# A change to a kernel

A Trainium2 kernel in raw Bass. Each change is traced through the code before it is run; then its result is given, and at the end why.

## The inputs

From the reference program:

~~~python
kernel_name = 'mk_adj_resnorm_d4_adj_r2_6f4469'
~~~

The reference program's inputs, by name, type and shape:

~~~text
x: float32 [8, 1024, 128]
adj: int32 [8, 1024, 1024]
L0_gnn_W: float32 [256, 128]
L0_gnn_b: float32 [128]
L1_gnn_W: float32 [128, 128]
L1_gnn_b: float32 [128]
L1_gnn_a: float32 [256]
L2_gnn_W: float32 [128, 128]
L2_gnn_a: float32 [256, 1]
L3_gnn_att_W: float32 [128, 128]
L3_gnn_W0: float32 [128, 128]
L3_gnn_b0: float32 [128]
L3_gnn_W1: float32 [128, 128]
L3_gnn_b1: float32 [128]
~~~

## The kernel

This version passes the check below. Parts that the changes do not touch are left out, as marked.

~~~python
import concourse.bass as bass
from concourse import mybir
from contextlib import ExitStack
F32 = mybir.dt.float32
BF16 = mybir.dt.bfloat16
I32 = mybir.dt.int32
U32 = mybir.dt.uint32
U8 = mybir.dt.uint8
ALU = mybir.AluOpType
ACT = mybir.ActivationFunctionType
AX = mybir.AxisListType
P = 128
SAMPLES = 25
NEG_SLOPE = 0.2
EPS = 1e-5
GROUP = 4
TOP = 32
PARTS = 3
HALF = 4
RING = 4
LOWEST = -3.0e38
RSQRT_GUESS = float(0x5f3759df)
class Signal:
    def __init__(self, ctx, nc, name, per, unit=1, ahead=0):
        self.sem = ctx.enter_context(nc.semaphore(name))
        self.per, self.unit, self.ahead = per, unit, ahead
    def at(self, b, k):
        return b * (self.per * self.unit) + (k + self.ahead) * self.unit
    def raised_by(self, instruction):
        return instruction.then_inc(self.sem, self.unit)
class Steps:
    def __init__(self, eng):
        self.settle = eng.drain
    def done(self, instruction):
        pass
    def link(self, instruction):
        self.settle()
FEED = {0: (1, 2), 1: (1, 3), 2: (2, 0), 3: (2, 1)}
SIDE = {"layer 0": [("keys", 1, 1)],
# ... lines 40 to 47 left out
def exists(b, ahead, graphs, in_loop):
    return in_loop or b + ahead < graphs
def build_graph_layers(nc, x, adj, w0, b0, w1, b1, a1, w2, a2, watt, w3a, b3a, w3b, b3b, out):
    B, N, C = x.shape
    T = N // P
    PAIRS = T // 2
    G = N // GROUP
    GP = P // GROUP
    LOOPED = B - 2
# ... lines 57 to 61 left out
    with ExitStack() as ctx:
        def sb(name, shape, dt=F32):
            return ctx.enter_context(nc.sbuf_tensor(name, shape, dt))
        def ps(name, shape, dt=F32):
            return ctx.enter_context(nc.psum_tensor(name, shape, dt))
        def signal(name, per, unit=1, ahead=0):
            return Signal(ctx, nc, name, per, unit, ahead)
        ident = sb("ident", [P, P])
# ... lines 70 to 75 left out
        bias_parts = sb("bias_parts", [PARTS, 4, 1, P], BF16)
        ones_bf = sb("ones_bf", [PARTS, P], BF16)
        gat_w = [sb(f"gat_w{l}", [P, P]) for l in range(2)]
        gat_wt = [sb(f"gat_wt{l}", [P, P]) for l in range(2)]
        gat_a = [sb(f"gat_a{l}", [P, 2]) for l in range(2)]
        gat_srow = [sb(f"gat_srow{l}", [P, 2, P]) for l in range(2)]
        b1_row = sb("b1_row", [1, P])
        b1_col = sb("b1_col", [P, 1])
        score_bias = sb("score_bias", [P, 2])
        neg_score_bias = sb("neg_score_bias", [P, 2])
        watt_sb = sb("watt_sb", [P, P])
        w3_sb = [sb(f"w3_sb{l}", [P, P]) for l in range(2)]
        adj_in = sb("adj_in", [P, 2, N], I32)
        adj_bf = sb("adj_bf", [P, 2, N], BF16)
        adj_u8 = [sb(f"adj_u8{i}", [P, T, N], U8) for i in range(2)]
        adj_t = [sb(f"adj_t{i}", [P, T, N], BF16) for i in range(2)]
        degree = [sb(f"degree{i}", [P, T]) for i in range(2)]
        isolated = [sb(f"isolated{i}", [P, T]) for i in range(2)]
        connected = [sb(f"connected{i}", [P, T]) for i in range(2)]
        pool_floor = [sb(f"pool_floor{i}", [P, T]) for i in range(2)]
        keys = sb("keys", [P, 2, G])
        top_keys = sb("top_keys", [P, 2, TOP])
        top_int = sb("top_int", [P, 2, TOP], I32)
        top_base = sb("top_base", [P, 2, TOP], I32)
        top_bit = sb("top_bit", [P, GROUP, 2, TOP], I32)
# ... lines 101 to 105 left out
        rows = sb("rows", [P, T, SAMPLES], U32)
        gathered = sb("gathered", [P, RING, SAMPLES * C])
        pooled = sb("pooled", [P, T, C])
        xs = [sb(f"xs{i}", [P, T, C]) for i in range(2)]
        xt = sb("xt", [P, N])
        row_gain = sb("row_gain", [P, N])
        queries = row_gain
        work = sb("work", [P, 3, N])
        relu_part = work[:, 0, :].rearrange("p (t c) -> p t c", t=T)
        exp_part = work[:, 1, :].rearrange("p (t c) -> p t c", t=T)
        probs_t = sb("probs_t", [P, T, N])
        pooled_t = probs_t[:, 0, :]
        bias_rest = work[0:PARTS, 2, 0:4 * P].rearrange("p (b a c) -> p b a c", b=4, a=1)
        bias_part = work[0:PARTS, 2, 4 * P:6 * P].bitcast(BF16).rearrange("p (b a c) -> p b a c", b=4, a=1)
        gat_arep = [work[:, 0, l * 2 * P:(l + 1) * 2 * P].rearrange("p (h c) -> p h c", h=2) for l in range(2)]
        b1_rep = work[:, 1, 0:P]
        group_key_i = row_gain[:, 0:G].bitcast(I32)
        values = sb("values", [P, T, C + 1])
        head = xt[:, :].rearrange("p (t c) -> p t c", t=T)
        iso_row = sb("iso_row", [1, N])
        x_sum = sb("x_sum", [P, 2])
        value_sum = sb("value_sum", [1, C + 1])
        n_nodes = sb("n_nodes", [1, 1])
        top_score = sb("top_score", [P, 2])
        recip_diag = sb("recip_diag", [P, 2, P])
# ... lines 131 to 144 left out
        error = sb("error", [P, T])
        offset = sb("offset", [P, T])
        turn = ps("turn", [P, T, P], BF16)
        packed = ps("packed", [P, 2, G])
        big = ps("big", [P, 4 * 512])
        side = ps("side", [P, N])
        low, high = big[:, 0:N], big[:, N:2 * N]
        low_t = low.rearrange("p (t c) -> p t c", t=T)
        high_t = high.rearrange("p (t c) -> p t c", t=T)
        heads = big[:, :].rearrange("p (t c) -> p t c", t=T)
        side_t = side[:, :].rearrange("p (t c) -> p t c", t=T)
        halves = [slice(0, 512), slice(512, 1024)]
        weights = ctx.enter_context(nc.semaphore("weights"))
        consts = ctx.enter_context(nc.semaphore("consts"))
        reps_ready = ctx.enter_context(nc.semaphore("reps_ready"))
        setup_psum = ctx.enter_context(nc.semaphore("setup_psum"))
        setup_done = ctx.enter_context(nc.semaphore("setup_done"))
        adj_loaded = [signal(f"adj_loaded{i}", T // 2, 16) for i in range(2)]
        x_loaded = [signal(f"x_loaded{i}", 1, 8) for i in range(2)]
        out_stored = signal("out_stored", 1, 16, ahead=1)
        adj_converted = signal("adj_converted", T)
        adj_narrowed = signal("adj_narrowed", T)
        adj_turned = signal("adj_turned", T)
        adj_t_ready = signal("adj_t_ready", T)
        packed_ready = signal("packed_ready", PAIRS)
        packed_read = signal("packed_read", PAIRS)
        rows_ready = signal("rows_ready", PAIRS)
        rows_gathered = [signal(f"rows_gathered{i}", T // RING * SAMPLES, 16) for i in range(RING)]
        gathers_begun = ctx.enter_context(nc.semaphore("gathers_begun"))
        rows_pooled = signal("rows_pooled", T)
# ... lines 175 to 201 left out
        xw_psum = signal("xw_psum", 4)
        xw_ready = signal("xw_ready", 4)
        logits_psum = signal("logits_psum", T)
        row_max = signal("row_max", T)
        att_exp = signal("att_exp", T)
        att_masked = signal("att_masked", T)
        att_turned = signal("att_turned", T)
        att_t_ready = signal("att_t_ready", T)
        diag_ready = signal("diag_ready", T)
        att_heads = signal("att_heads", 4)
        att_tanh = signal("att_tanh", 4, ahead=1)
        block = ctx.enter_context(nc.Block())
        N_CONST = 7 + GROUP
        loads = [(w0_sb[:, :, :], w0.rearrange("(h p) o -> p h o", p=P)),
                 (gat_w[0][:, :], w1), (gat_w[1][:, :], w2),
                 (gat_a[0][:, :], a1.rearrange("(h p) -> p h", p=P)),
                 (gat_a[1][:, :], a2.rearrange("(h p) a -> p (h a)", p=P)),
                 (b1_row[:, :], b1.rearrange("(a c) -> a c", a=1)),
                 (b1_col[:, :], b1.rearrange("(p a) -> p a", a=1)),
                 (watt_sb[:, :], watt), (w3_sb[0][:, :], w3a), (w3_sb[1][:, :], w3b),
                 ] + [(bias_in[:, i, :, :], bias.rearrange("(a b c) -> a b c", a=1, b=1).to_broadcast([PARTS, 1, P]))
                      for i, bias in enumerate((b0, b1, b3a, b3b))]
        WEIGHTS_IN = 16 * len(loads)
        @block.sync
        def _(sp):
            def load_adj(b, t):
                if not (isinstance(b, int) and b == 0 and t < 2):
                    sp.wait_ge(adj_narrowed.sem, adj_narrowed.at(b, t - 1))
                adj_loaded[t % 2].raised_by(sp.dma_start(adj_in[:, t % 2, :], adj_tiles[b, t]))
            def load_x(b, slot):
                if not (isinstance(b, int) and b < 2):
                    sp.wait_ge(out_stored.sem, out_stored.at(b - 1, 0))
                sp.dma_start(xs[slot][:, :, :], x_tiles[b]).then_inc(x_loaded[slot].sem, 16)
            def graph(b, slot, in_loop):
                if exists(b, 1, B, in_loop):
                    load_x(b + 1, 1 - slot)
                    for t in range(6, T):
                        load_adj(b + 1, t)
                if exists(b, 2, B, in_loop):
                    for t in range(6):
                        load_adj(b + 2, t)
                sp.wait_ge(x_normed2.sem, x_normed2.at(b, 4))
                out_stored.raised_by(sp.dma_start(out_tiles[b], xs[slot][:, :, :]))
            sp.sem_inc(out_stored.sem, out_stored.unit)
            for t in range(2):
                load_adj(0, t)
            for dst, src in loads:
                with nc.allow_non_contiguous_dma(reason="small weights"):
                    sp.dma_start(dst, src).then_inc(weights, 16)
            for t in range(2, T):
                load_adj(0, t)
            load_x(0, 0)
            for t in range(6):
                load_adj(1, t)
            with sp.Fori(0, LOOPED // 2) as two:
                graph(two * 2, 0, True)
                graph(two * 2 + 1, 1, True)
            for b in range(LOOPED, B):
                graph(b, b % 2, False)
            sp.wait_ge(out_stored.sem, out_stored.at(B, 0))
        @block.gpsimd
        def _(pool):
            nc.gpsimd.memset(ident[:, :], 0.0).then_inc(consts, 1)
            nc.gpsimd.memset(pack_w[:, :], 0.0).then_inc(consts, 1)
            nc.gpsimd.memset(ones[:, :], 1.0).then_inc(consts, 1)
            nc.gpsimd.iota(group_key_i, pattern=[[-(1 << GROUP), G]], base=G << GROUP,
                           channel_multiplier=0).then_inc(consts, 1)
            pool.wait_ge(consts, 4)
            nc.gpsimd.affine_select(out=ident[:, :], in_=ident[:, :], compare_op=ALU.not_equal, fill=1.0,
                                    base=0, pattern=[[-1, P]], channel_multiplier=1).then_inc(consts, 1)
            for bit in range(GROUP):
                nc.gpsimd.affine_select(out=pack_w[:, :], in_=pack_w[:, :], compare_op=ALU.not_equal,
                                        fill=float(1 << bit), base=bit, pattern=[[GROUP, GP]],
                                        channel_multiplier=-1).then_inc(consts, 1)
                pool.wait_ge(consts, 6 + bit)
            nc.gpsimd.memset(value_sum[:, C:C + 1], float(N)).then_inc(consts, 1)
            nc.gpsimd.memset(n_nodes[:, :], float(N)).then_inc(consts, 1)
            def gather(b, t):
                if t % 2 == 0:
                    pool.wait_ge(rows_ready.sem, rows_ready.at(b, t // 2 + 1))
                if not (isinstance(b, int) and b == 0 and t < RING):
                    pool.wait_ge(rows_pooled.sem, rows_pooled.at(b, t - RING + 1))
                pool.sem_inc(gathers_begun, 1)
                for k in range(SAMPLES):
                    rows_gathered[t % RING].raised_by(pool.indirect_dma_start(
                        out=gathered[:, t % RING, k * C:(k + 1) * C], out_offset=None, in_=x_rows,
                        in_offset=bass.IndirectOffsetOnAxis(ap=rows[:, t, k:k + 1], axis=0),
                        bounds_check=B * N - 1, oob_is_err=False))
            for t in range(T):
                gather(0, t)
            with pool.Fori(1, B) as b:
                for t in range(T):
                    gather(b, t)
        @block.scalar
        def _(act):
            def convert(b, slot, pair):
                for t in (2 * pair, 2 * pair + 1):
                    act.wait_ge(adj_loaded[t % 2].sem, adj_loaded[t % 2].at(b, t // 2 + 1))
                    adj_converted.raised_by(nc.scalar.activation(
                        adj_bf[:, t % 2, :], adj_in[:, t % 2, :], ACT.Copy,
                        accum_out=degree[slot][:, t:t + 1]))
            def narrow(b, slot, pair, reused=False):
                if pair == 0 and reused:
                    act.wait_ge(att_masked.sem, att_masked.at(b - 2, T))
                for t in (2 * pair, 2 * pair + 1):
                    adj_narrowed.raised_by(nc.scalar.copy(adj_u8[slot][:, t, :], adj_in[:, t % 2, :]))
            def take_turned(b, slot, t):
                act.wait_ge(adj_turned.sem, adj_turned.at(b, t + 1))
                adj_t_ready.raised_by(nc.scalar.copy(adj_t[slot][:, :, t * P:(t + 1) * P], turn[:, :, :]))
            def feed(b, slot, layer, part, in_loop):
                ahead, pair = FEED[layer]
                if exists(b, ahead, B, in_loop):
                    if part == 0:
                        convert(b + ahead, (slot + ahead) % 2, pair)
                        if layer != 2:
                            narrow(b + ahead, (slot + ahead) % 2, pair)
                    else:
                        for t in (2 * pair, 2 * pair + 1):
                            take_turned(b + ahead, (slot + ahead) % 2, t)
            def take_xt(b, layer):
                if layer == 0 and not (isinstance(b, int) and b == 0):
                    act.wait_ge(x_normed.sem, x_normed.at(b, 0))
                for h in range(2):
                    act.wait_ge(x_turned.sem, x_turned.at(b, 2 * layer + h + 1))
                    xt_ready.raised_by(nc.scalar.activation(xt[:, halves[h]], low[:, halves[h]], ACT.Copy,
                                                            accum_out=x_sum[:, h:h + 1]))
            def norm_half(b, slot, layer):
                act.wait_ge(norm_scale.sem, norm_scale.at(b, layer + 1))
                for t in range(T // 2, T):
                    if layer == 3 and t == T - 1:
                        act.wait_ge(x_normed.sem, x_normed.at(b, 4))
                    last = nc.scalar.activation(xs[slot][:, t, :], xs[slot][:, t, :], ACT.Identity,
                                                scale=rstd[:, t:t + 1], bias=offset[:, t:t + 1])
                x_normed2.raised_by(last)
            def take_xw(b, step, src):
                for h in range(2):
                    tiles = slice(HALF * h, HALF * h + HALF)
                    act.wait_ge(xw_psum.sem, xw_psum.at(b, 2 * step + h + 1))
                    xw_ready.raised_by(nc.scalar.copy(values[:, tiles, 0:C], src[:, tiles, :]))
            def gat(b, slot, layer, in_loop):
                l = layer - 1
                take_xt(b, layer)
                act.wait_ge(row_psum.sem, row_psum.at(b, layer))
                act.wait_ge(shifts_ready.sem, shifts_ready.at(b, layer))
                nc.scalar.activation(col_gain[:, :], col_gap[:, :], ACT.Exp, scale=NEG_SLOPE - 1.0,
                                     bias=col_shift[:, 0:1])
                row_gain_ready.raised_by(nc.scalar.activation(row_gain[:, :], low, ACT.Exp, scale=1.0 - NEG_SLOPE,
                                                              bias=row_shift[:, 0:1]))
                value_gain_ready.raised_by(nc.scalar.activation(
                    values[:, :, C:C + 1].rearrange("p t a -> p (t a)"), col_gap[:, :], ACT.Exp))
                act.wait_ge(sum_psum.sem, sum_psum.at(b, layer))
                sum_ready.raised_by(nc.scalar.copy(value_sum[:, 0:C], side[0:1, 512:512 + C]))
                act.wait_ge(value_gain_ready.sem, value_gain_ready.at(b, layer))
                for t in range(T):
                    if t % HALF == 0:
                        act.wait_ge(z_psum.sem, z_psum.at(b, 2 * l + t // HALF + 1))
                    last = nc.scalar.activation(values[:, t, 0:C], high_t[:, t, :], ACT.Copy,
                                                scale=values[:, t, C:C + 1])
# ... lines 360 to 371 left out
            def graph(b, slot, in_loop):
                take_xt(b, 0)
                act.wait_ge(iso_turned.sem, iso_turned.at(b, 1))
                iso_ready.raised_by(nc.scalar.copy(iso_row[:, :], side[0:1, :]))
                for h in range(2):
                    act.wait_ge(pooled_turned.sem, pooled_turned.at(b, h + 1))
                    pooled_t_ready.raised_by(nc.scalar.copy(pooled_t[:, halves[h]], high[:, halves[h]]))
                feed(b, slot, 0, 0, in_loop)
                feed(b, slot, 0, 1, in_loop)
                norm_half(b, slot, 0)
                gat(b, slot, 1, in_loop)
                gat(b, slot, 2, in_loop)
                take_xt(b, 3)
                act.wait_ge(q_psum.sem, q_psum.at(b, 1))
                q_ready.raised_by(nc.scalar.mul(queries[:, :], high, float(C) ** -0.5))
                take_xw(b, 0, low_t)
                for t in range(T + 2):
                    if t < T:
                        act.wait_ge(row_max.sem, row_max.at(b, t + 1))
                        if t >= 3:
                            act.wait_ge(att_turned.sem, att_turned.at(b, t - 2))
                        att_exp.raised_by(nc.scalar.activation(work[:, t % 3, :], (low, high)[t % 2], ACT.Exp,
                                                               bias=neg_max[:, t:t + 1]))
                    if t >= 2:
                        act.wait_ge(att_turned.sem, att_turned.at(b, t - 1))
                        att_t_ready.raised_by(nc.scalar.copy(probs_t[:, :, (t - 2) * P:(t - 1) * P], side_t))
                if exists(b, 2, B, in_loop):
                    narrow(b + 2, slot, FEED[2][1], True)
                for h in range(2):
                    act.wait_ge(att_heads.sem, att_heads.at(b, h + 1))
                    att_tanh.raised_by(nc.scalar.activation(xt[:, halves[h]], low[:, halves[h]], ACT.Tanh))
                take_xw(b, 1, high_t)
                feed(b, slot, 3, 0, in_loop)
                act.wait_ge(att_tanh.sem, att_tanh.at(b, 2))
                act.wait_ge(xw_ready.sem, xw_ready.at(b, 4))
                for h in range(2):
                    tiles = slice(HALF * h, HALF * h + HALF)
                    act.wait_ge(att_heads.sem, att_heads.at(b, 2 + h + 1))
                    att_tanh.raised_by(nc.scalar.activation(head[:, tiles, :], low_t[:, tiles, :], ACT.Tanh))
                feed(b, slot, 3, 1, in_loop)
                norm_half(b, slot, 3)
            def first_feed(b, pair):
                convert(b, b, pair)
                for t in (2 * pair, 2 * pair + 1):
                    take_turned(b, b, t)
                narrow(b, b, pair)
            act.wait_ge(consts, N_CONST)
            att_tanh.raised_by(nc.scalar.copy(ident_bf[:, :], ident[:, :]))
            nc.scalar.copy(group_key[:, :], group_key_i).then_inc(setup_done, 1)
            first_feed(0, 0)
            act.wait_ge(setup_psum, 1)
            for l in range(2):
                nc.scalar.copy(gat_wt[l][:, :], side[:, l * P:(l + 1) * P])
            nc.scalar.copy(score_bias[:, 0:1], side[:, 256:257])
            nc.scalar.mul(neg_score_bias[:, 0:1], side[:, 256:257], -1.0)
            nc.scalar.mul(score_bias[:, 1:2], side[:, 256:257], 0.0)
            nc.scalar.mul(neg_score_bias[:, 1:2], side[:, 256:257], 0.0).then_inc(setup_done, 1)
            act.wait_ge(setup_psum, 2)
            for l in range(2):
                last = nc.scalar.copy(gat_srow[l][:, :, :], high[:, l * 2 * P:(l + 1) * 2 * P].rearrange(
                    "p (h c) -> p h c", h=2))
            last.then_inc(setup_done, 1)
            for b, pair in [(0, 1), (0, 2), (0, 3), (1, 0), (1, 1)]:
                first_feed(b, pair)
            with act.Fori(0, LOOPED // 2) as two:
                graph(two * 2, 0, True)
                graph(two * 2 + 1, 1, True)
            for b in range(LOOPED, B):
                graph(b, b % 2, False)
        @block.tensor
        def _(pe):
            def turn_adj(b, slot, t):
                pe.wait_ge(adj_converted.sem, adj_converted.at(b, t + 1))
                if not (isinstance(b, int) and b == 0 and t == 0):
                    pe.wait_ge(adj_t_ready.sem, adj_t_ready.at(b, t))
                for j in range(T):
                    last = nc.tensor.transpose(turn[:, j, :], adj_bf[:, t % 2, j * P:(j + 1) * P], ident_bf[:, :])
                adj_turned.raised_by(last)
            def pack(b, slot, pair):
                if not (isinstance(b, int) and b == 0 and pair == 0):
                    pe.wait_ge(packed_read.sem, packed_read.at(b, pair))
                for t in (2 * pair, 2 * pair + 1):
                    pe.wait_ge(adj_t_ready.sem, adj_t_ready.at(b, t + 1))
                    for j in range(T):
                        last = nc.tensor.matmul(packed[:, t % 2, j * GP:(j + 1) * GP],
                                                adj_t[slot][:, j, t * P:(t + 1) * P], pack_w[:, :],
                                                start=True, stop=True)
                packed_ready.raised_by(last)
            def feed_pair(b, slot, pair):
                turn_adj(b, slot, 2 * pair)
                turn_adj(b, slot, 2 * pair + 1)
                pack(b, slot, pair)
            def feed(b, slot, layer, in_loop):
                ahead, pair = FEED[layer]
                if exists(b, ahead, B, in_loop):
                    feed_pair(b + ahead, (slot + ahead) % 2, pair)
            def add_bias(dst, i):
                for h in range(2):
                    nc.tensor.matmul(dst[:, HALF * h:HALF * h + HALF, :], ones_bf[:, :],
                                     bias_parts[:, i, :, :].to_broadcast([PARTS, HALF, P]),
                                     start=True, stop=False, skip_group_check=True)
            def project(dst, w, tiles, biased):
                for t in tiles:
                    last = nc.tensor.matmul(dst[:, t, :], xt[:, t * P:(t + 1) * P], w, start=not biased,
                                            stop=True, skip_group_check=True)
                return last
            def turn_x(b, slot, layer):
                for h in range(2):
                    if layer:
                        half_normed = (x_normed, x_normed2)[h]
                        pe.wait_ge(half_normed.sem, half_normed.at(b, layer))
                    for t in range(HALF * h, HALF * h + HALF):
                        last = nc.tensor.transpose(low[:, t * P:(t + 1) * P], xs[slot][:, t, :], ident[:, :])
                    x_turned.raised_by(last)
# ... lines 486 to 529 left out
            def graph(b, slot, in_loop):
# ... lines 531 to 601 left out
                feed(b, slot, 3, in_loop)
            pe.wait_ge(consts, N_CONST)
            pe.wait_ge(setup_done, 1)
            feed_pair(0, 0, 0)
# ... lines 606 to 609 left out
            for h in range(2):
                last = nc.tensor.matmul(side[:, 256:257], b1_rep, gat_a[0][:, h:h + 1],
                                        start=(h == 0), stop=(h == 1))
            last.then_inc(setup_psum, 1)
            pe.wait_ge(setup_done, 2)
            for l in range(2):
                w = gat_w[0] if l == 0 else gat_wt[1]
                for h in range(2):
                    last = nc.tensor.matmul(high[:, (2 * l + h) * P:(2 * l + h + 1) * P], w[:, :],
                                            gat_arep[l][:, h, :], start=True, stop=True)
            last.then_inc(setup_psum, 1)
            pe.wait_ge(setup_done, 3)
            for b, pair in [(0, 1), (0, 2), (0, 3), (1, 0), (1, 1)]:
                feed_pair(b, b, pair)
            with pe.Fori(0, LOOPED // 2) as two:
                graph(two * 2, 0, True)
                graph(two * 2 + 1, 1, True)
            for b in range(LOOPED, B):
                graph(b, b % 2, False)
        @block.vector
        def _(dve):
            steps = Steps(dve)
            done, settle, link = steps.done, steps.settle, steps.link
            def bc(ap, shape):
                return ap.to_broadcast(shape)
            def top_32(dst, src):
                for k in range(0, TOP, 8):
                    if k:
                        for i in range(2):
                            done(nc.vector.match_replace(out=src[i], in_to_replace=dst[:, i, k - 8:k],
                                                         in_values=src[i], imm_value=0.0))
                        settle()
                    for i in range(2):
                        done(nc.vector.max(dst[:, i, k:k + 8], src[i]))
                    settle()
            def find_keys(b, slot, pair):
                two = slice(2 * pair, 2 * pair + 2)
                dve.wait_ge(packed_ready.sem, packed_ready.at(b, pair + 1))
                nc.vector.tensor_scalar(isolated[slot][:, two], degree[slot][:, two], 0.0, None, ALU.is_equal)
                nc.vector.tensor_scalar(connected[slot][:, two], degree[slot][:, two], 0.0, None, ALU.is_gt)
                nc.vector.tensor_scalar(pool_floor[slot][:, two], degree[slot][:, two], float(SAMPLES), LOWEST,
                                        ALU.is_gt, ALU.mult)
                for i in range(2):
                    done(nc.vector.scalar_tensor_tensor(out=keys[:, i, :], in0=packed[:, i, :], scalar=0.0,
                                                        in1=group_key[:, :], op0=ALU.is_gt, op1=ALU.mult))
                settle()
                packed_read.raised_by(nc.vector.tensor_tensor(keys[:, :, :], keys[:, :, :], packed[:, :, :], ALU.add))
                settle()
                top_32(top_keys, [keys[:, i, :] for i in range(2)])
            def find_members(b, slot, pair):
                two = slice(2 * pair, 2 * pair + 2)
                link(nc.vector.tensor_copy(top_int[:, :, :], top_keys[:, :, :]))
                done(nc.vector.tensor_scalar(top_base[:, :, :], top_int[:, :, :], GROUP, 2,
                                             ALU.logical_shift_right, ALU.logical_shift_left))
                for bit in range(GROUP):
                    done(nc.vector.tensor_scalar(top_bit[:, bit, :, :], top_int[:, :, :], bit, 1,
                                                 ALU.logical_shift_right, ALU.bitwise_and))
                settle()
                for bit in range(GROUP):
                    done(nc.vector.scalar_tensor_tensor(out=members[:, :, bit, :], in0=top_base[:, :, :],
                                                        scalar=float(bit), in1=top_bit[:, bit, :, :],
                                                        op0=ALU.subtract, op1=ALU.mult))
                settle()
                top_32(top_members, [members[:, i, :, :].rearrange("p g k -> p (g k)") for i in range(2)])
                first = top_members[:, :, 0:SAMPLES]
                link(nc.vector.scalar_tensor_tensor(out=missing[:, :, :], in0=first, scalar=0.0,
                                                    in1=bc(top_members[:, :, 0:1], [P, 2, SAMPLES]),
                                                    op0=ALU.is_equal, op1=ALU.mult))
                link(nc.vector.tensor_tensor(row_f[:, :, :], missing[:, :, :], first, ALU.add))
                link(nc.vector.tensor_scalar(row_f[:, :, :], row_f[:, :, :], -1.0, float(N), ALU.mult, ALU.add))
                rows_ready.raised_by(nc.vector.tensor_scalar(rows[:, two, :], row_f[:, :, :], float(N - 1),
                                                             row_base[:, 0:1], ALU.min, ALU.add))
                if pair == PAIRS - 1:
                    dve.wait_ge(rows_ready.sem, rows_ready.at(b, PAIRS))
                    link(nc.vector.tensor_scalar(row_base[:, :], row_base[:, :], float(N), None, ALU.add))
            def pool_tile(b, slot, t):
                ring = rows_gathered[t % RING]
                dve.wait_ge(ring.sem, ring.at(b, (t // RING + 1) * SAMPLES))
                if t == 0 and not (isinstance(b, int) and b == 0):
                    dve.wait_ge(pooled_turned.sem, pooled_turned.at(b, 0))
                link(nc.vector.tensor_reduce(
                    pooled[:, t, :], gathered[:, t % RING, :].rearrange("p (k c) -> p c k", k=SAMPLES), AX.X, ALU.max))
                rows_pooled.raised_by(nc.vector.tensor_scalar(
                    pooled[:, t, :], pooled[:, t, :], connected[slot][:, t:t + 1], pool_floor[slot][:, t:t + 1],
                    ALU.mult, ALU.max))
            def side_work(b, slot, place, in_loop):
                stages = {"keys": find_keys, "members": find_members, "pool": pool_tile}
                for stage, ahead, i in SIDE[place]:
                    if exists(b, ahead, B, in_loop):
                        stages[stage](b + ahead, (slot + ahead) % 2, i)
# ... lines 700 to 724 left out
            def gat(b, slot, layer, in_loop):
                side_work(b, slot, f"gat {layer}", in_loop)
                l = layer - 1
                dve.wait_ge(col_row_psum.sem, col_row_psum.at(b, layer))
                col_row_read.raised_by(nc.vector.tensor_reduce(top_score[:, 1:2], high, AX.X, ALU.max))
                dve.wait_ge(row_psum.sem, row_psum.at(b, layer))
                link(nc.vector.tensor_reduce(top_score[:, 0:1], low, AX.X, ALU.max))
                link(nc.vector.tensor_scalar(neg_top[:, :], top_score[:, 1:2], -1.0, neg_score_bias[:, l:l + 1],
                                             ALU.mult, ALU.add))
                dve.wait_ge(cols_psum.sem, cols_psum.at(b, layer))
                cols = side[:, 0:2 * T].rearrange("p (t h) -> p h t", h=2)
                done(nc.vector.tensor_scalar(col_gap[:, :], cols[:, 1, :], score_bias[:, l:l + 1], neg_top[:, 0:1],
# ... lines 737 to 741 left out
                shifts_ready.raised_by(nc.vector.tensor_scalar(col_shift[:, :], crest[:, :], NEG_SLOPE - 1.0, None,
                                                               ALU.mult))
                dve.wait_ge(row_gain_ready.sem, row_gain_ready.at(b, layer))
                for j in range(T):
                    gat_probs.raised_by(nc.vector.scalar_tensor_tensor(
# ... lines 747 to 749 left out
                for t in range(0, T, 2):
                    dve.wait_ge(gat_heads.sem, gat_heads.at(b, (l * T + t) // 2 + 1))
                    gat_recip.raised_by(nc.vector.reciprocal(recip[:, t:t + 2], heads[:, t:t + 2, C]))
                for h in range(2):
# ... lines 754 to 762 left out
            def graph(b, slot, in_loop):
                flat = xs[slot][:, :, :].rearrange("p t c -> p (t c)")
                side_work(b, slot, "layer 0", in_loop)
                for h in range(2):
                    dve.wait_ge(sage_psum.sem, sage_psum.at(b, h + 1))
                    link(nc.vector.scalar_tensor_tensor(out=flat[:, halves[h]], in0=low[:, halves[h]], scalar=0.0,
                                                        in1=flat[:, halves[h]], op0=ALU.max, op1=ALU.add))
                layer_norm(slot)
                gat(b, slot, 1, in_loop)
                gat(b, slot, 2, in_loop)
                side_work(b, slot, "attention", in_loop)
                for t in range(T + 1):
                    if t < T:
                        dve.wait_ge(logits_psum.sem, logits_psum.at(b, t + 1))
                        row_max.raised_by(nc.vector.tensor_reduce(neg_max[:, t:t + 1], (low, high)[t % 2], AX.X,
                                                                  ALU.max, negate=True))
                    if t >= 1:
                        dve.wait_ge(att_exp.sem, att_exp.at(b, t))
                        att_masked.raised_by(nc.vector.scalar_tensor_tensor(
                            out=work[:, (t - 1) % 3, :], in0=adj_u8[slot][:, t - 1, :],
                            scalar=isolated[slot][:, t - 1:t], in1=work[:, (t - 1) % 3, :],
                            op0=ALU.add, op1=ALU.mult, accum_out=row_sum[:, t - 1:t]))
                        settle()
                        link(nc.vector.reciprocal(recip[:, t - 1:t], row_sum[:, t - 1:t]))
                        if t >= 3:
                            dve.wait_ge(att_turned.sem, att_turned.at(b, t - 2))
                        diag_ready.raised_by(nc.vector.tensor_scalar(
                            recip_diag[:, (t + 1) % 2, :], ident[:, :], recip[:, t - 1:t], None, ALU.mult))
                side_work(b, slot, "steps", in_loop)
                for h in range(2):
                    dve.wait_ge(att_tanh.sem, att_tanh.at(b, 2 + h + 1))
                    link(nc.vector.tensor_tensor(
                        flat[:, halves[h]], flat[:, halves[h]],
                        head[:, HALF * h:HALF * h + HALF, :].rearrange("p t c -> p (t c)"), ALU.add))
                layer_norm(slot)
                side_work(b, slot, "end", in_loop)
            x_normed.raised_by(nc.vector.memset(row_base[:, :], 0.0))
            dve.wait_ge(consts, N_CONST)
            settle()
            dve.wait_ge(setup_done, 1)
            find_keys(0, 0, 0)
            find_members(0, 0, 0)
            dve.wait_ge(weights, WEIGHTS_IN)
            for l in range(2):
                for h in range(2):
# ... lines 808 to 810 left out
            for k in range(PARTS):
                link(nc.vector.tensor_copy(bias_part, bias_in[:, :, :, :] if k == 0 else bias_rest))
                link(nc.vector.tensor_tensor(bias_rest, bias_in[:, :, :, :] if k == 0 else bias_rest, bias_part,
                                             ALU.subtract))
                if k == 0:
                    last = nc.vector.tensor_scalar(bias_parts[:, :, :, :], bias_part, ident[0:PARTS, 0:1], None,
                                                   ALU.mult)
                else:
                    last = nc.vector.scalar_tensor_tensor(
                        out=bias_parts[:, :, :, :], in0=bias_part, scalar=ident[0:PARTS, k:k + 1],
                        in1=bias_parts[:, :, :, :], op0=ALU.mult, op1=ALU.add)
                settle()
            for pair in range(1, PAIRS):
                find_keys(0, 0, pair)
                find_members(0, 0, pair)
            for t in range(T):
                if t == 4:
                    find_keys(1, 1, 0)
                    find_members(1, 1, 0)
                pool_tile(0, 0, t)
            dve.wait_ge(setup_done, 3)
            with dve.Fori(0, LOOPED // 2) as two:
                graph(two * 2, 0, True)
                graph(two * 2 + 1, 1, True)
            for b in range(LOOPED, B):
                graph(b, b % 2, False)
_INS = ['x', 'adj', 'L0_gnn_W', 'L0_gnn_b', 'L1_gnn_W', 'L1_gnn_b', 'L1_gnn_a', 'L2_gnn_W', 'L2_gnn_a',
        'L3_gnn_att_W', 'L3_gnn_W0', 'L3_gnn_b0', 'L3_gnn_W1', 'L3_gnn_b1']
def kernel(**inputs):
    import numpy as _np
    import concourse.bacc as _bacc
    from concourse import mybir as _mybir
# ... lines 843 to 845 left out
    for name in _INS:
        a = _np.ascontiguousarray(inputs[name])
        arrays[f"in_{name}_dram"] = a
        args.append(nc.dram_tensor(f"in_{name}_dram", a.shape, _mybir.dt.from_np(a.dtype), kind="ExternalInput").ap())
    out = nc.dram_tensor("out_0_dram", inputs["x"].shape, _mybir.dt.float32, kind="ExternalOutput").ap()
# ... lines 851 to 854 left out
~~~

## The check

Each version is built for the chip and then run in the instruction-level simulator with its race detector on. The run must end, and the outputs must be finite and agree with the reference within bounds. A version can fail by a data race, a semaphore race, a deadlock, NaN or inf, wrong values, a read of memory that it has not written, or a refusal by the build. The simulator fills memory that was never written with NaN and refuses most reads of bytes that still belong to an earlier tile.

## Change 1, to the kernel above

~~~diff
--- before.py
+++ after.py
@@ -3,6 +3,7 @@
 from contextlib import ExitStack
 F32 = mybir.dt.float32
 BF16 = mybir.dt.bfloat16
+F16 = mybir.dt.float16
 I32 = mybir.dt.int32
 U32 = mybir.dt.uint32
 U8 = mybir.dt.uint8
@@ -19,6 +20,9 @@
 HALF = 4
 RING = 4
 LOWEST = -3.0e38
+CHOSEN = (2, 3, 5)
+PICK = 4
+PICKS = -(-SAMPLES // PICK)
 RSQRT_GUESS = float(0x5f3759df)
 class Signal:
     def __init__(self, ctx, nc, name, per, unit=1, ahead=0):
@@ -85,6 +89,10 @@
         neg_score_bias = sb("neg_score_bias", [P, 2])
         watt_sb = sb("watt_sb", [P, P])
         w3_sb = [sb(f"w3_sb{l}", [P, P]) for l in range(2)]
+        node_id_i = sb("node_id_i", [P, T], I32)
+        node_id = sb("node_id", [P, T])
+        ident_h = sb("ident_h", [P, P], F16)
+        list_h = sb("list_h", [P, SAMPLES], F16)
         adj_in = sb("adj_in", [P, 2, N], I32)
         adj_bf = sb("adj_bf", [P, 2, N], BF16)
         adj_u8 = [sb(f"adj_u8{i}", [P, T, N], U8) for i in range(2)]
@@ -115,6 +123,13 @@
         exp_part = work[:, 1, :].rearrange("p (t c) -> p t c", t=T)
         probs_t = sb("probs_t", [P, T, N])
         pooled_t = probs_t[:, 0, :]
+        x_parts = [probs_t[:, i, 0:N // 2].bitcast(BF16) for i in range(PARTS)]
+        x_rest = probs_t[:, 3, :]
+        id_row = [probs_t[:, i, N // 2:N // 2 + PICK * P // 2].bitcast(F16) for i in range(2)]
+        best_t = probs_t[:, 2, N // 2:N // 2 + P]
+        pick_max = probs_t[:, 3, 0:PICKS * P].rearrange("p (g n) -> p g n", g=PICKS)
+        one_hot = [[probs_t[:, 4 + 2 * i + j // 4, j % 4 * 256:j % 4 * 256 + 256].bitcast(BF16) for j in range(T)]
+                   for i in range(2)]
         bias_rest = work[0:PARTS, 2, 0:4 * P].rearrange("p (b a c) -> p b a c", b=4, a=1)
         bias_part = work[0:PARTS, 2, 4 * P:6 * P].bitcast(BF16).rearrange("p (b a c) -> p b a c", b=4, a=1)
         gat_arep = [work[:, 0, l * 2 * P:(l + 1) * 2 * P].rearrange("p (h c) -> p h c", h=2) for l in range(2)]
@@ -154,6 +169,17 @@
         heads = big[:, :].rearrange("p (t c) -> p t c", t=T)
         side_t = side[:, :].rearrange("p (t c) -> p t c", t=T)
         halves = [slice(0, 512), slice(512, 1024)]
+        id_psum = [low[:, half] for half in halves]
+        picked = [high[:, half] for half in halves]
+        x_split = ctx.enter_context(nc.semaphore("x_split"))
+        list_ready = signal("list_ready", 1)
+        ids_spread = signal("ids_spread", PICKS)
+        ids_ready = signal("ids_ready", PICKS)
+        one_hot_ready = signal("one_hot_ready", PICKS)
+        picked_ready = signal("picked_ready", PICKS)
+        pick_maxed = signal("pick_maxed", PICKS)
+        best_ready = signal("best_ready", 1)
+        best_turned = signal("best_turned", 1)
         weights = ctx.enter_context(nc.semaphore("weights"))
         consts = ctx.enter_context(nc.semaphore("consts"))
         reps_ready = ctx.enter_context(nc.semaphore("reps_ready"))
@@ -211,7 +237,7 @@
         att_heads = signal("att_heads", 4)
         att_tanh = signal("att_tanh", 4, ahead=1)
         block = ctx.enter_context(nc.Block())
-        N_CONST = 7 + GROUP
+        N_CONST = 8 + GROUP
         loads = [(w0_sb[:, :, :], w0.rearrange("(h p) o -> p h o", p=P)),
                  (gat_w[0][:, :], w1), (gat_w[1][:, :], w2),
                  (gat_a[0][:, :], a1.rearrange("(h p) -> p h", p=P)),
@@ -245,12 +271,12 @@
             sp.sem_inc(out_stored.sem, out_stored.unit)
             for t in range(2):
                 load_adj(0, t)
+            load_x(0, 0)
             for dst, src in loads:
                 with nc.allow_non_contiguous_dma(reason="small weights"):
                     sp.dma_start(dst, src).then_inc(weights, 16)
             for t in range(2, T):
                 load_adj(0, t)
-            load_x(0, 0)
             for t in range(6):
                 load_adj(1, t)
             with sp.Fori(0, LOOPED // 2) as two:
@@ -276,8 +302,9 @@
                 pool.wait_ge(consts, 6 + bit)
             nc.gpsimd.memset(value_sum[:, C:C + 1], float(N)).then_inc(consts, 1)
             nc.gpsimd.memset(n_nodes[:, :], float(N)).then_inc(consts, 1)
+            nc.gpsimd.iota(node_id_i[:, :], pattern=[[P, T]], base=0, channel_multiplier=1).then_inc(consts, 1)
             def gather(b, t):
-                if t % 2 == 0:
+                if t % 2 == 0 or isinstance(b, int):
                     pool.wait_ge(rows_ready.sem, rows_ready.at(b, t // 2 + 1))
                 if not (isinstance(b, int) and b == 0 and t < RING):
                     pool.wait_ge(rows_pooled.sem, rows_pooled.at(b, t - RING + 1))
@@ -288,7 +315,11 @@
                         in_offset=bass.IndirectOffsetOnAxis(ap=rows[:, t, k:k + 1], axis=0),
                         bounds_check=B * N - 1, oob_is_err=False))
             for t in range(T):
-                gather(0, t)
+                if t in CHOSEN:
+                    for _ in range(SAMPLES):
+                        pool.sem_inc(rows_gathered[t % RING].sem, 16)
+                else:
+                    gather(0, t)
             with pool.Fori(1, B) as b:
                 for t in range(T):
                     gather(b, t)
@@ -431,8 +462,23 @@
                 last = nc.scalar.copy(gat_srow[l][:, :, :], high[:, l * 2 * P:(l + 1) * 2 * P].rearrange(
                     "p (h c) -> p h c", h=2))
             last.then_inc(setup_done, 1)
-            for b, pair in [(0, 1), (0, 2), (0, 3), (1, 0), (1, 1)]:
-                first_feed(b, pair)
+            def take_ids(i, following):
+                for g in range(PICKS):
+                    w = min(PICK, SAMPLES - PICK * g) * P
+                    act.wait_ge(ids_spread.sem, ids_spread.at(i, g + 1))
+                    if i or g >= 2:
+                        act.wait_ge(one_hot_ready.sem, one_hot_ready.at(i, g - 1))
+                    ids_ready.raised_by(nc.scalar.copy(id_row[(i + g) % 2][:, 0:w], id_psum[(i + g) % 2][:, 0:w]))
+                    if g == PICKS // 2:
+                        convert(following[0], *following)
+                for t in (2 * following[1], 2 * following[1] + 1):
+                    take_turned(following[0], following[0], t)
+                narrow(following[0], *following)
+            first_feed(0, 1)
+            first_feed(0, 2)
+            take_ids(0, (0, 3))
+            take_ids(1, (1, 0))
+            take_ids(2, (1, 1))
             with act.Fori(0, LOOPED // 2) as two:
                 graph(two * 2, 0, True)
                 graph(two * 2 + 1, 1, True)
@@ -619,7 +665,39 @@
                                             gat_arep[l][:, h, :], start=True, stop=True)
             last.then_inc(setup_psum, 1)
             pe.wait_ge(setup_done, 3)
-            for b, pair in [(0, 1), (0, 2), (0, 3), (1, 0), (1, 1)]:
+            def pick_rows(i):
+                def spread_ids(g):
+                    if i or g >= 2:
+                        pe.wait_ge(ids_ready.sem, ids_ready.at(i, g - 1))
+                    for k in range(PICK * g, min(PICK * g + PICK, SAMPLES)):
+                        last = nc.tensor.matmul(id_psum[(i + g) % 2][:, k % PICK * P:(k % PICK + 1) * P],
+                                                list_h[:, k:k + 1].to_broadcast([P, P]), ident_h[:, :],
+                                                start=True, stop=True)
+                    ids_spread.raised_by(last)
+                pe.wait_ge(list_ready.sem, list_ready.at(i, 1))
+                spread_ids(0)
+                spread_ids(1)
+                for g in range(PICKS):
+                    w = min(PICK, SAMPLES - PICK * g) * P
+                    pe.wait_ge(one_hot_ready.sem, one_hot_ready.at(i, g + 1))
+                    if i or g >= 2:
+                        pe.wait_ge(pick_maxed.sem, pick_maxed.at(i, g - 1))
+                    for j in range(T):
+                        for part in range(PARTS):
+                            last = nc.tensor.matmul(picked[(i + g) % 2][:, 0:w], x_parts[part][:, j * P:(j + 1) * P],
+                                                    one_hot[(i + g) % 2][j][:, 0:w],
+                                                    start=(j == 0 and part == 0),
+                                                    stop=(j == T - 1 and part == PARTS - 1))
+                    picked_ready.raised_by(last)
+                    if g + 2 < PICKS:
+                        spread_ids(g + 2)
+                pe.wait_ge(best_ready.sem, best_ready.at(i, 1))
+                best_turned.raised_by(nc.tensor.transpose(side[:, 0:P], best_t, ident[:, :]))
+            feed_pair(0, 0, 1)
+            feed_pair(0, 0, 2)
+            pe.wait_ge(x_split, 1)
+            for i, (b, pair) in enumerate([(0, 3), (1, 0), (1, 1)]):
+                pick_rows(i)
                 feed_pair(b, b, pair)
             with pe.Fori(0, LOOPED // 2) as two:
                 graph(two * 2, 0, True)
@@ -820,14 +898,60 @@
                         out=bias_parts[:, :, :, :], in0=bias_part, scalar=ident[0:PARTS, k:k + 1],
                         in1=bias_parts[:, :, :, :], op0=ALU.mult, op1=ALU.add)
                 settle()
-            for pair in range(1, PAIRS):
-                find_keys(0, 0, pair)
-                find_members(0, 0, pair)
-            for t in range(T):
-                if t == 4:
-                    find_keys(1, 1, 0)
-                    find_members(1, 1, 0)
-                pool_tile(0, 0, t)
+            def make_one_hot(i, g):
+                w = min(PICK, SAMPLES - PICK * g) * P
+                dve.wait_ge(ids_ready.sem, ids_ready.at(i, g + 1))
+                if i or g >= 2:
+                    dve.wait_ge(picked_ready.sem, picked_ready.at(i, g - 1))
+                for j in range(T):
+                    last = nc.vector.tensor_scalar(one_hot[(i + g) % 2][j][:, 0:w], id_row[(i + g) % 2][:, 0:w],
+                                                   node_id[:, j:j + 1], None, ALU.is_equal)
+                one_hot_ready.raised_by(last)
+            def max_pick(i, g):
+                n = min(PICK, SAMPLES - PICK * g)
+                dve.wait_ge(picked_ready.sem, picked_ready.at(i, g + 1))
+                pick_maxed.raised_by(nc.vector.tensor_reduce(
+                    pick_max[:, g, :], picked[(i + g) % 2][:, 0:n * P].rearrange("p (k n) -> p n k", k=n),
+                    AX.X, ALU.max))
+            def pool_chosen(i, meanwhile, before_last):
+                t = CHOSEN[i]
+                if i:
+                    dve.wait_ge(ids_spread.sem, ids_spread.at(i, 0))
+                list_ready.raised_by(nc.vector.tensor_copy(list_h[:, :], rows[:, t, :]))
+                for g in range(PICKS):
+                    make_one_hot(i, g)
+                    if g >= 1:
+                        max_pick(i, g - 1)
+                    for stage, b, k in meanwhile.get(g, []):
+                        stage(b, b, k)
+                max_pick(i, PICKS - 1)
+                settle()
+                best_ready.raised_by(nc.vector.tensor_reduce(
+                    best_t, pick_max[:, :, :].rearrange("p g n -> p n g"), AX.X, ALU.max))
+                for stage, b, k in before_last:
+                    stage(b, b, k)
+                dve.wait_ge(best_turned.sem, best_turned.at(i, 1))
+                rows_pooled.raised_by(nc.vector.tensor_scalar(
+                    pooled[:, t, :], side[:, 0:P], connected[0][:, t:t + 1], pool_floor[0][:, t:t + 1],
+                    ALU.mult, ALU.max))
+            find_keys(0, 0, 1)
+            find_members(0, 0, 1)
+            nc.vector.tensor_copy(node_id[:, :], node_id_i[:, :])
+            nc.vector.tensor_copy(ident_h[:, :], ident[:, :])
+            dve.wait_ge(x_loaded[0].sem, x_loaded[0].at(0, 2))
+            x_flat = xs[0][:, :, :].rearrange("p t c -> p (t c)")
+            for part in range(PARTS):
+                rest = x_rest if part else x_flat
+                link(nc.vector.tensor_copy(x_parts[part], rest))
+                if part < PARTS - 1:
+                    link(nc.vector.tensor_tensor(x_rest, rest, x_parts[part], ALU.subtract))
+            dve.sem_inc(x_split, 1)
+            pool_chosen(0, {1: [(find_keys, 0, 2)], 3: [(find_members, 0, 2)], 5: [(pool_tile, 0, 0)]},
+                        [(pool_tile, 0, 1)])
+            pool_chosen(1, {1: [(find_keys, 0, 3)], 3: [(find_members, 0, 3)]}, [])
+            pool_chosen(2, {1: [(pool_tile, 0, 4)], 3: [(find_keys, 1, 0)], 5: [(find_members, 1, 0)]}, [])
+            pool_tile(0, 0, 6)
+            pool_tile(0, 0, 7)
             dve.wait_ge(setup_done, 3)
             with dve.Fori(0, LOOPED // 2) as two:
                 graph(two * 2, 0, True)
~~~

### Trace

1. Hunks in order.
 - Constants: F16, `CHOSEN = (2, 3, 5)`, PICK 4, PICKS = 7.
 - SBUF: `node_id_i`, `node_id`, `ident_h`, `list_h`.
 - Views inside `probs_t`: `x_parts`, `x_rest`, `id_row`, `best_t`, `pick_max`, `one_hot`.
 - PSUM views of `low` (`id_psum`) and `high` (`picked`), and nine semaphores.
 - `N_CONST` 12. `load_x(0, 0)` moves ahead of the weight loads.
 - Pool: a new iota, an extra `rows_ready` wait, and for t in 2, 3, 5 of graph 0 the gather becomes 25 `sem_inc(..., 16)`.
 - Scalar: `take_ids`. Tensor: `pick_rows`. Vector: `make_one_hot`, `max_pick`, `pool_chosen`, and a new order of setup.

2. Constants and loads. `consts` gets 4 + 1 + 4 + 2 + 1 = 12 = 8 + GROUP, so `node_id_i` is complete before Vector passes `dve.wait_ge(consts, N_CONST)`. `x_loaded[0].at(0, 2)` is 0 + 2·8 = 16, one full DMA increment. `load_x(0, 0)` takes no wait because b < 2. The weights count is untouched.

3. Views of `probs_t` (rows of 1024 fp32).
 - `x_parts[i]`: row i, 0:512, giving 1024 bf16.
 - `id_row[i]`: rows 0 and 1, 512:768, giving 512 fp16.
 - `best_t`: row 2, 512:640.
 - `x_rest`: row 3, whole; `pick_max`: row 3, 0:896.
 - `one_hot`: rows 4 to 7, four blocks of 256 words each.
 
 Only `x_rest` and `pick_max` overlap. `x_rest` is last read by `link(nc.vector.tensor_copy(x_parts[part], rest))` for part 2, whose drain precedes any `max_pick`. The drain also precedes `dve.sem_inc(x_split, 1)`, so Tensor sees finished parts, and `ident_h` and `node_id` too.

4. Values. `list_h` copies uint32 ids of graph 0, at most 1023, exact in fp16. The matmul with `list_h[:, k:k + 1].to_broadcast([P, P])` as stationary and `ident_h` gives out[m, n] = id[n, k] on every partition. The one-hot compare then selects node p + 128j. Three bf16 parts carry about 24 bits of x, and 24 matmuls accumulate in one bank with `start` only on the first. Does `start=True` on each of the four id matmuls in one bank spoil anything? The Trainium skill says on its PSUM page that only bits are cleared, not data, and nothing accumulates there. Values agree, given that `x_tiles`, whose definition is left out, has tile t as node t·128 + p.

5. Double buffers. Let n = 7i + g; the slot (i + g) % 2 equals n % 2. Spread n waits `ids_ready` ≥ n − 1, so the copy of n − 2 has ended. The Scalar copy waits `ids_spread` ≥ n + 1 and `one_hot_ready` ≥ n − 1. One-hot waits `ids_ready` ≥ n + 1 and `picked_ready` ≥ n − 1. The pick waits `one_hot_ready` ≥ n + 1 and `pick_maxed` ≥ n − 1. First trips n = 0, 1 need no reuse wait. At n = 7 (i = 1, g = 0) the waits are 6, meaning n = 5 is done, the same slot. At n = 20 they are 19, so n = 18 is done. `list_h` is rewritten after `ids_spread.at(i, 0)` = 7i. All hold.

6. Banks. `id_psum` uses big's banks 0 and 1, `picked` banks 2 and 3. Scalar reads bank 0 only while Tensor writes bank 1 or the picked banks, by the waits of step 5. `side[:, 0:P]` is written after `best_ready`; for i = 1 that follows Vector's read for i = 0. After i = 2, Vector's read of `side` is followed only by `rows_pooled`, and Tensor's first write of `side` in `graph(0)` sits in lines left out, so whether it waits on that read is not shown.

7. Could the setup stall? Vector's `find_keys(0, 0, 2)` at g = 1 needs `feed_pair(0, 0, 2)`, issued before `pe.wait_ge(x_split, 1)`. Its `packed_read` ≥ 2 comes from `find_keys` of pairs 0 and 1, both ahead of `x_split`. `find_keys(0, 0, 3)` in the second round needs `feed_pair(0, 0, 3)`, which follows `pick_rows(0)` and whose turns are served at the end of `take_ids(0, (0, 3))`. `find_keys(1, 1, 0)` in the third round needs `feed_pair(1, 1, 0)`, after `pick_rows(1)`. `convert` at g = 3 needs only loads, released by earlier narrows. No cycle appears.

8. `rows_pooled` order on Vector is tiles 0, 1, 2, 3, 4, 5, 6, 7. Gather 4 waits 1, gather 6 waits 3, gather 7 waits 4; the counts match those tiles. `gathers_begun` now gets 5 instead of 8 from graph 0. No printed line waits on it; a waiter in left-out lines cannot be judged.

9. The replaced increments, per ring semaphore, in units of 16.
 - Ring 2: 25 `sem_inc` for t = 2, then 25 gathers of t = 6. The only graph 0 wait is `pool_tile(0, 0, 6)` at 50, which needs every one.
 - Ring 3: the same with t = 3 and t = 7.
 - Ring 0: gathers 0 and 4; gather 4 waits for tile 0 to be pooled.
 - Ring 1: the gathers of t = 1 come first, then 25 `sem_inc` for t = 5. Here the wait `ring.at(0, 25)` = 400 of `pool_tile(0, 0, 1)` does exist.

10. Is the t = 5 batch held until that wait has passed? In the old code `gather(0, 5)` ran `pool.wait_ge(rows_pooled.sem, rows_pooled.at(b, t - RING + 1))` = 2, which tile 1's pooling raises. The branch `if t in CHOSEN:` skips `gather` and that wait with it. The nearest preceding Pool wait is gather 4's: `rows_ready` ≥ 3 and `rows_pooled` ≥ 1. The latter is raised by `(pool_tile, 0, 0)` at g = 5 of `pool_chosen(0, ...)`. `(pool_tile, 0, 1)` comes later, in `before_last`, after the one-hot of g = 6, two max picks and the best reduce.

11. Could something else order them? Pool then issues 25 gathers of t = 4 and runs the 25 increments on ring 1's semaphore. Nothing among these waits for tile 1's DMAs or for Vector's wait at 400. A gather's issue is not its completion: the DMA page of the Trainium skill says DMAs on one engine are not ordered, and that increments from another DMA in flight sharing a semaphore can fill a count before the data lands. So 400 can be met by part of t = 1's DMA increments plus some of t = 5's `sem_inc`. In the likely timing t = 1 has landed long before, so values may well be right, but no edge orders the increments with that wait.

12. Later ring 1 use: gather (1, 1) waits `rows_pooled.at(1, -2)` = 6, that is after tile 5, so the next waits are clean. Gather 4 reads rows of pair 2, ready at `rows_ready` 3. `find_members(1, 1, 0)` rewrites `rows[:, 0:2]` after tiles 0 and 1 were pooled, so those gathers are done, if tile 1's wait for 400 counted only its own gathers.

13. Weighing. Data flow, double buffers and progress hold on the printed lines. The `side` handover into `graph(0)` stays open because its lines are left out. The certain missing order is ring 1: Vector's wait at 400 can be met by t = 5's increments instead of t = 1's gathers. The forecast is a semaphore race reported there; a pass would need a detector that accepts the observed timing.

Verdict before the run: it fails with a semaphore race (chance of passing: 17 in 100).

### Result

The version failed with a semaphore race.

~~~text
SemaphoreRace: Pool (I-599) increments semaphore 127:rows_gathered1 from 400 to 416 and is not ordered after DVE (I-6387)'s wait for it >= 400, which can be met by Pool (I-398) (incremented it to 16), Pool (I-401) (incremented it to 32), Pool (I-404) (incremented it to 48), Pool (I-407) (incremented it to 64), Pool (I-410) (incremented it to 80), Pool (I-413) (incremented it to 96), Pool (I-416) (incremented it to 112), Pool (I-419) (incremented it to 128), Pool (I-422) (incremented it to 144), Pool (I-425) (incremented it to 160), Pool (I-428) (incremented it to 176), Pool (I-431) (incremented it to 192), Pool (I-434) (incremented it to 208), Pool (I-437) (incremented it to 224), Pool (I-440) (incremented it to 240), Pool (I-443) (incremented it to 256), Pool (I-446) (incremented it to 272), Pool (I-449) (incremented it to 288), Pool (I-452) (incremented it to 304), Pool (I-455) (increm
~~~

## Trying a fix

Step 10 found this: Pool's I-599, the step from 400 to 416 on `rows_gathered1`, is the first increment for t = 5, and I-6387 is tile 1's wait. The skipped `rows_pooled` ≥ 2 must return; only t = 5 succeeds another tile on its ring among `CHOSEN`.

~~~diff
--- before.py
+++ after.py
@@ -317,4 +317,6 @@
             for t in range(T):
                 if t in CHOSEN:
+                    if t >= RING:
+                        pool.wait_ge(rows_pooled.sem, rows_pooled.at(0, t - RING + 1))
                     for _ in range(SAMPLES):
                         pool.sem_inc(rows_gathered[t % RING].sem, 16)
~~~

For t = 5 Pool now waits for count 2, raised by tile 1's pooling after its wait for 400, so every t = 5 increment is ordered. Tile 1 needs only gathers already issued and tensor work that never waits on Pool's later lines, so no deadlock appears. The risk left is a hidden fault, chiefly Tensor's first write of `side` in graph 0 against Vector's read for tile 5, whose guard is left out. Chance of passing: 77 in 100.

The patched version stopped with an error in the simulator.

~~~text
RuntimeError: Attempt to update semaphore #127 rows_gathered1 but it's being used by a software dma
~~~

### A second try, on top of the first

The race message is gone and an error it hid now shows, so the order was right but the patch fell short. Pool may not raise `rows_gathered1`: its 25 gathers of t = 1 have tied it to software DMA. Those had all landed, 25 · 16 = 400, before the new wait ended, so waiting longer likely cures nothing. Semaphores 2 and 3 mix both kinds too, and stood at 400 at their first DMA, where the Trainium skill's DMA page asks for 0. The increments of t = 2, 3, 5 must go and `pool_tile` must count only real gathers: ring 1 waits 25 for tile 1; tiles 6 and 7 wait 25; later graphs wait 25 less on rings 1 to 3. `gathers_begun` returns to 8. Tensor also waits for tile 5's read of `side`, which step 6 left open.

~~~diff
--- before.py
+++ after.py
@@ -317,8 +317,5 @@
             for t in range(T):
                 if t in CHOSEN:
-                    if t >= RING:
-                        pool.wait_ge(rows_pooled.sem, rows_pooled.at(0, t - RING + 1))
-                    for _ in range(SAMPLES):
-                        pool.sem_inc(rows_gathered[t % RING].sem, 16)
+                    pool.sem_inc(gathers_begun, 1)
                 else:
                     gather(0, t)
@@ -702,4 +699,5 @@
                 pick_rows(i)
                 feed_pair(b, b, pair)
+            pe.wait_ge(rows_pooled.sem, rows_pooled.at(0, 6))
             with pe.Fori(0, LOOPED // 2) as two:
                 graph(two * 2, 0, True)
@@ -765,5 +763,7 @@
             def pool_tile(b, slot, t):
                 ring = rows_gathered[t % RING]
-                dve.wait_ge(ring.sem, ring.at(b, (t // RING + 1) * SAMPLES))
+                first = isinstance(b, int) and b == 0
+                skipped = sum(1 for c in CHOSEN if c % RING == t % RING and (c < t or not first))
+                dve.wait_ge(ring.sem, ring.at(b, (t // RING + 1 - skipped) * SAMPLES))
                 if t == 0 and not (isinstance(b, int) and b == 0):
                     dve.wait_ge(pooled_turned.sem, pooled_turned.at(b, 0))
~~~

Only gathers now raise the ring semaphores. Graph 0 leaves rings 1 to 3 at 25 and ring 0 at 50; graph 1 waits 50 then 75 on ring 1, matching the gathers. The next gathers still wait for `rows_pooled` 5 to 8, after each ring's last wait. Tensor's new wait for 6 needs nothing that Tensor issues later. Any left-out reader of `rows_gathered` would see lower counts, and a fault in the unprinted graph lines could still show. Chance of passing: 83 in 100.

The patched version passed the check.

The run confirms the three hunks together, not on a chip. The ring fault is cured: bare increments are gone and `pool_tile` counts real gathers. The added `gathers_begun` increment and Tensor's wait for `rows_pooled` 6 guard against left-out lines, and either may be unneeded. The refusal names ring 1 alone. Pool runs its increments for t = 2 and t = 3 earlier, before any gather on rings 2 and 3, and no message refuses them. That they too must go rests on the DMA page's rule of 0 at first use, not on a run.

## Why change 1 failed

The deciding rule is behind the first message: an increment that a wait for at least a count does not count, but that could fill the count in place of one it counts, must be ordered after that wait, or after the increments that the wait counts. The bare increments for t = 5 were ordered after neither, since a gather's increment comes when its DMA completes and Pool did not wait for that. Before the change, the wait for `rows_pooled` inside `gather(0, 5)` gave that order on ring 1.

The second run shows a rule that the race had hidden. The simulator refuses an engine's `sem_inc` on a semaphore that a software DMA is using. The first try had restored the order, with tile 1's gathers landed and counted, and the update was still refused. Before the change only gathers raised these semaphores in the printed lines, so this rule held.

A chip could be harmed by the missing order: the DMA page of the Trainium skill says a shared count can fill before an earlier transfer lands, so Vector could pool unfinished rows. Not run.

The trace in hindsight. The forecast was right. Steps 9 to 11 decided it, and they hold. Step 9 listed the bare increments beside the gathers on rings 1, 2 and 3 but did not ask whether an engine may raise a software DMA's semaphore at all; the first try's run showed that.

Step 4 assumed the layout of `x_tiles`, and steps 6 and 8 left points to unprinted lines. The runs do not settle step 6's doubt about `side`. The patched version orders it with `pe.wait_ge(rows_pooled.sem, rows_pooled.at(0, 6))`, but whether the version without that wait races there is not run. Step 8's question about `gathers_begun` stays open too.

To carry over. When a gather is replaced by bare increments to keep a semaphore's count, check that each increment is still ordered after every earlier wait on that semaphore that does not count it, or after the increments which that wait counts, since the skipped call may have carried the wait that ordered it. Check also that an engine may raise that semaphore at all; if software DMAs use it, drop the increments and lower the counts that are waited for.
